# A change to a kernel

A Trainium2 kernel in raw Bass. Each change is traced through the code before it is run; then its result is given, and at the end why.

## The inputs

From the reference program:

~~~python
kernel_name = 'mk_seq_postln_d1_jaxref_r8_438e2a'
~~~

The reference program's inputs, by name, type and shape:

~~~text
L0_attn_x: float32 [4, 1024, 256]
L0_attn_wq: float32 [256, 256]
L0_attn_wk: float32 [256, 256]
L0_attn_wv: float32 [256, 256]
L0_attn_wo: float32 [256, 256]
L0_ffn_w_gate: int8 [256, 1024]
L0_ffn_w_up: int8 [256, 1024]
L0_ffn_w_down: int8 [1024, 256]
L0_ffn_s_gate: float32 [1024]
L0_ffn_s_up: float32 [1024]
L0_ffn_s_down: float32 [256]
~~~

## The kernel

This version passes the check below. Parts that the changes do not touch are left out, as marked.

~~~python
import concourse.bass as bass
from concourse import mybir
from contextlib import ExitStack
def build_attention_ffn_block(nc, x_nat, x_cols, w_qkv, w_out, rope_cos, rope_sin,
                              w_gate, w_up, w_down, s_gate, s_up, s_down, out):
    fp32, fp32r, bf16, i8 = mybir.dt.float32, mybir.dt.float32r, mybir.dt.bfloat16, mybir.dt.int8
    ALU, ACT, AX = mybir.AluOpType, mybir.ActivationFunctionType, mybir.AxisListType
    ds = bass.ds
    P = 128
    TOKENS, C = x_nat.shape
    BATCH = 4
    T = TOKENS // BATCH
    NH, HD = 16, 16
    HALF = HD // 2
    INTER = 4 * w_gate.shape[1]
    KC = C // P
    NB = 512
    CH = NB
    CHUNKS = TOKENS // CH
    TPC = CH // P
    G = 4
    GROUPS = BATCH * NH // G
    GPB = NH // G
    KT = T // P
    QC = T // CH
# ... lines 26 to 31 left out
    OT = INTER // P
# ... lines 33 to 36 left out
    MPC = G * TPC
    MPG = QC * MPC
    EPC = KT * G
    FIRST_T = MPC + 2
    q_parts = nc.dram_tensor("q_parts", [BATCH * C, PARTS, T], bf16).ap()
    k_parts = nc.dram_tensor("k_parts", [BATCH * C, PARTS, T], bf16).ap()
# ... lines 43 to 46 left out
    with ctx:
        def sb_in(stack, name, shape, dt):
            return stack.enter_context(nc.sbuf_tensor(name, shape, dt))
        def sb(name, shape, dt):
            return sb_in(ctx, name, shape, dt)
        def sem(name):
            return ctx.enter_context(nc.semaphore(name))
        v_all = sb("v_all", [P, BATCH, GPB, KT, G * HD], fp32)
        wo_sb = sb("wo_sb", [P, KC, C], fp32)
        wg_sb = sb("wg_sb", [P, KC, INTER], fp32r)
        wu_sb = sb("wu_sb", [P, KC, INTER], fp32r)
        wd_sb = sb("wd_sb", [P, OT, C], fp32r)
# ... lines 59 to 62 left out
        ident_f = sb("ident_f", [P, P], fp32)
        ident_b = sb("ident_b", [P, P], bf16)
        with ExitStack() as late:
            f_hi = [sb_in(late, f"f_hi{s}", [P, OT, CH], fp32r) for s in range(2)]
            f_lo = [sb_in(late, f"f_lo{s}", [P, OT, CH], fp32r) for s in range(2)]
# ... lines 68 to 93 left out
        y_in = sb("y_in", [P, KC, CH], fp32)
        r_in = sb("r_in", [P, KC, CH], fp32)
        x_in = sb("x_in", [P, TPC, C], fp32)
        y_n = sb("y_n", [P, KC, CH], fp32)
        res1 = sb("res1", [P, TPC, C], fp32)
        x1 = [sb(f"x1_{s}", [P, TPC, C], fp32) for s in range(2)]
        x1t_hi = [sb(f"x1t_hi{s}", [P, KC, CH], fp32r) for s in range(2)]
        x1t_lo = [sb(f"x1t_lo{s}", [P, KC, CH], fp32r) for s in range(2)]
        silu = sb("silu", [P, 2, CH], fp32)
        fused = sb("fused", [P, 2, CH], fp32)
        res2 = sb("res2", [P, TPC, C], fp32)
        out_sb = sb("out_sb", [P, TPC, C], fp32)
        st = sb("st", [P, 2, TPC, 6], fp32)
        ln_mean = sb("ln_mean", [P, 2, TPC], fp32)
        ln_diff = sb("ln_diff", [P, 2, TPC], fp32)
        ln_dev = sb("ln_dev", [P, 2, TPC], fp32)
        var_eps = sb("var_eps", [P, 2, TPC], fp32)
        rstd = sb("rstd", [P, 2, TPC], fp32)
        ps = ctx.enter_context(nc.psum_tensor("ps", [P, 8 * NB], fp32))
        bank = [ps[:, b * NB:(b + 1) * NB] for b in range(8)]
        score = bank[0:2]
        mscore = [ps[:, 4 * NB:6 * NB], ps[:, 6 * NB:8 * NB]]
        pv = bank[2]
        mx_t = bank[3].bitcast(bf16)
# ... lines 118 to 125 stand in the diff
        x_loaded = [sem(f"x_loaded{s}") for s in range(2)]
        w_hi_done, w_lo_done = sem("w_hi_done"), sem("w_lo_done")
        x_hi_done, x_lo_done = sem("x_hi_done"), sem("x_lo_done")
        proj_done = sem("proj_done")
        proj_read = [sem(f"proj_read{b}") for b in range(8)]
        rope_terms = [sem(f"rope_terms{s}") for s in range(2)]
# ... lines 132 to 141 left out
        q_loaded = [[sem(f"q_loaded{p}_{qc}") for qc in range(QC)] for p in range(2)]
# ... lines 143 to 145 left out
        mscore_free = [sem(f"mscore_free{k}") for k in range(2)]
        mx_step, mx_split, mx_transposed = sem("mx_step"), sem("mx_split"), sem("mx_transposed")
        mx_copied, shift_loaded = sem("mx_copied"), sem("shift_loaded")
        score_full = sem("score_full")
        exp_done = [sem(f"exp_done{k}") for k in range(2)]
        pv_done, pv_free = sem("pv_done"), sem("pv_free")
        o_stored = [sem(f"o_stored{p}") for p in range(2)]
# ... lines 153 to 159 stand in the diff
        rstd_ready = [sem(f"rstd_ready{k}") for k in range(2)]
        x1_ready = sem("x1_ready")
        b_done, x1t_hi_done, x1t_ready = sem("b_done"), sem("x1t_hi_done"), sem("x1t_ready")
        ffn_cast = sem("ffn_cast")
        g_full, u_full = sem("g_full"), sem("u_full")
        silu_done = [sem(f"silu_done{k}") for k in range(2)]
        fused_done = [sem(f"fused_done{k}") for k in range(2)]
        f_hi_done = sem("f_hi_done")
        f_lo_done = [sem(f"f_lo_done{k}") for k in range(2)]
        d_done, down_read = sem("d_done"), sem("down_read")
        out_ready, out_stored = sem("out_ready"), sem("out_stored")
        START = 1
        from_start = [*proj_read[:2], *proj_read[4:6], *v_copied, *rest_done, *lo_done, *rope_added, *parts_stored,
                      score_full, pv_done, pv_free, *o_stored, *silu_done,
                      *fused_done, d_done, down_read, *f_lo_done, out_stored]
        PARTS_STORE = 16
# ... lines 176 to 182 stand in the diff
        def _(sp):
            def load_x(n, s):
                sp.dma_start(x_raw[:, s, :, :],
                             x_cols.rearrange("(k p) t -> p k t", p=P)[:, :, ds(n * CH, CH)])\
                  .then_inc(x_loaded[s], 16)
            def load_w(n):
# ... lines 189 to 197 left out
            for n, w in enumerate((w_gate, w_up)):
                sp.dma_start(w8_sb[:, n, :].rearrange("p (k o) -> p k o", k=KC),
                             w.rearrange("(k p) o -> p k o", p=P)).then_inc(ffn_loaded, 16)
            sp.dma_start(w8_sb[:, 2, :].rearrange("p (k o) -> p k o", k=OT),
                         w_down.rearrange("(k p) o -> p k o", p=P)).then_inc(ffn_loaded, 16)
            sp.dma_start(wo_sb[:, :, :], w_out.rearrange("(k p) o -> p k o", p=P)).then_inc(ffn_loaded, 16)
            sp.dma_start(sg_sb[:, :], s_gate).then_inc(ffn_loaded, 16)
            sp.dma_start(su_sb[:, :], s_up).then_inc(ffn_loaded, 16)
            sp.dma_start(sd_sb[:, :], s_down.unsqueeze(0).to_broadcast([P, C])).then_inc(ffn_loaded, 16)
# ... lines 207 to 217 left out
            def load_shift(c, rc):
                p, qc = (rc // QC) % 2, rc % QC
                sp.wait_ge(mx_copied, c + 1)
                sp.dma_start(q_stack[p][STACK:SHIFT, qc, :, :].rearrange("a h q -> a (h q)"), mx_rows[:, :])\
                  .then_inc(shift_loaded, 16)
            def phase1(i, last, load_first=False):
                for s in range(2):
                    n = 2 * i + s
                    if not last:
                        sp.wait_ge(x_loaded[0], 16)
# ... lines 228 to 233 left out
                    for a in (1, 0, 3, 2):
                        if last and s == 1 and a == 0:
                            load_shift(0, 0)
                        dst = (q_parts if a < 2 else k_parts)
                        rows = dst[ds(i * C, C), :, s * CH:(s + 1) * CH]\
                            .rearrange("(m j) part t -> j m part t", j=2)[a % 2]
                        sp.wait_ge(x_loaded[0], 16)
                        sp.wait_ge(lo_done[a], START + n + 1)
                        sp.dma_start(rows, parts[:, a, :, :]).then_inc(parts_stored[a], 16)
            with sp.Fori(0, BATCH - 2) as i:
                phase1(i, False)
            for a in range(4):
                sp.wait_ge(parts_stored[a], START + PARTS_STORE * QC)
            phase1(BATCH - 2, False, True)
            phase1(BATCH - 1, True)
            def store_o(i, k):
                c, p, qc = 4 * i + k, k % 2, k % QC
                g = 2 * i + k // QC
                sp.wait_ge(x_loaded[0], 16)
                sp.wait_ge(pv_free, START + c + 1)
                for h in range(G):
                    sp.dma_start(y_raw[ds(g * G * HD + h * HD, HD), qc * CH:(qc + 1) * CH],
                                 o_sb[2 * HD * h:2 * HD * h + HD, p, :]).then_inc(o_stored[p], 16)
                sp.dma_start(row_sums[ds(g * G, G), qc * CH:(qc + 1) * CH],
                             o_sb[HD:P:2 * HD, p, :]).then_inc(o_stored[p], 16)
# ... lines 259 to 273 stand in the diff
                      .then_inc(y_loaded, 16)
                    sp.dma_start(r_in[:, k, :],
# ... lines 276 to 295 stand in the diff
                    sp.wait_ge(score_full, START + 2 * QC * EPC * i + QC * EPC)
                    load_k(2 * i + 2, 0)
# ... lines 298 to 342 stand in the diff
                p, rg = (r // MPG) % 2, r % MPG
                qc, h, qt = rg // MPC, (rg % MPC) // TPC, rg % TPC
                if half == 0:
                    pe.wait_ge(mscore_free[r % 2], MPG * i + r // 2)
                ins = nc.tensor.matmul(mscore[r % 2][:, half * NB:(half + 1) * NB],
                                       q_stack[p][0:STACK, qc, h, qt * P:(qt + 1) * P],
                                       k_stack[p][0:STACK, h, half * NB:(half + 1) * NB],
                                       start=True, stop=True)
                if half == 1:
                    ins.then_inc(mscore_full, 1)
            def transpose_max(c, dst):
                pe.wait_ge(mx_split, c + 1)
                pe.wait_ge(mx_copied, c)
                nc.tensor.transpose(dst[:, 0:P], mx_parts[:, :], ident_b[:, :]).then_inc(mx_transposed, 1)
            def first_maxima(r):
# ... lines 358 to 361 left out
                if r == FIRST_T + 1:
                    pe.wait_ge(mx_copied, 1)
                for half in range(2):
                    max_scores(0, r, half)
                if r == FIRST_T:
                    pe.wait_ge(mscore_free[(r - 1) % 2], (r + 1) // 2)
                    transpose_max(0, first_mx_t)
            def phase1(i, maxima=(None, None)):
                for s in range(2):
                    n = 2 * i + s
                    first = maxima[s]
                    pe.wait_ge(x_lo_done, n + 1)
                    for b in range(8):
                        if b in (0, 3, 4):
                            pe.wait_ge(w_lo_done, (0, 3, 4).index(b) + 1)
# ... lines 377 to 381 left out
                        passes = [(w, x, k) for w, x in w_x for k in range(KC)]
                        if b % 4 < 3:
                            cols = slice((3 * (b // 4) + b % 4) * P, (3 * (b // 4) + b % 4 + 1) * P)
                            for m, (w, x, k) in enumerate(passes):
                                ins = nc.tensor.matmul(p1_bank[b], w[:, k, cols], x[:, k, :],
                                                       start=(m == 0), stop=(m == len(passes) - 1))
                        else:
                            for t in range(2):
                                tile = slice((2 * (b // 4) + t) * P, (2 * (b // 4) + t + 1) * P)
                                for m, (w, x, k) in enumerate(passes):
                                    ins = nc.tensor.matmul(p1_bank[b][:, t * C:(t + 1) * C], x[:, k, tile],
                                                           w[:, k, 6 * P:8 * P],
                                                           start=(m == 0), stop=(m == len(passes) - 1))
                        ins.then_inc(proj_done, 1)
                        if first is not None:
                            first_maxima(first + b)
            with pe.Fori(0, BATCH - 2) as i:
                phase1(i)
            pe.wait_ge(consts_done, 2)
            phase1(BATCH - 2, (None, 0))
            phase1(BATCH - 1, (LEAD // 3, 2 * LEAD // 3))
            def scores(t, rt, h):
                p, qc, kt = (rt // (QC * KT)) % 2, (rt // KT) % QC, rt % KT
# ... lines 405 to 408 left out
            def times_v(t, rt):
                p, kt = (rt // (QC * KT)) % 2, rt % KT
                for k in range(2):
                    pe.wait_ge(exp_done[k], 2 * (t + 1))
                for h in range(G):
                    ins = nc.tensor.matmul(pv[2 * HD * h:2 * HD * (h + 1), :], v_ones[p][:, kt, h, :],
                                           probs[:, rt % 2, h, :], start=(kt == 0), stop=(kt == KT - 1),
                                           skip_group_check=True)
                ins.then_inc(pv_done, 1)
# ... lines 418 to 423 stand in the diff
            def phase2(i, last):
                for j in range(STEPS):
                    t = STEPS * i + j
                    if (j + 1) == QC * KT:
                        pe.wait_ge(ones_done, 4)
                    if (j + 1) % KT == 0 and not (last and j == STEPS - 1):
                        pe.wait_ge(shift_loaded, SHIFT_LOAD * (4 * i + (j + 1) // KT + 1))
                    r = 2 * j + LEAD
                    ahead = not (last and r >= 2 * MPG)
                    behind = not (last and j == STEPS - 1)
                    if ahead and r % MPC == 0:
                        p, qc = (r // MPG) % 2, (r // MPC) % QC
                        if qc == 0:
                            pe.wait_ge(k_loaded[p], STACK_LOAD * (i + 1 + (r // MPG) // 2))
                        pe.wait_ge(q_loaded[p][qc], STACK_LOAD * (i + 1 + (r // MPG) // 2))
                    for h, halves in enumerate((((0, 0),), ((0, 1), (1, 0)), ((1, 1),), ())):
                        if behind:
                            scores(t + 1, j + 1, h)
                        if ahead:
                            for u, half in halves:
                                max_scores(i, r + u, half)
                    if j % KT == 0:
                        pe.wait_ge(pv_free, START + 4 * i + j // KT)
# ... lines 447 to 518 stand in the diff
            for s in range(2):
                phase3(CHUNKS - 2 + s, s, 1 - s)
        @block.scalar
        def _(act):
            def x_high(n, i, s):
                act.wait_ge(x_loaded[s], 16 * (i + 1))
                nc.scalar.activation(x_hi[s][:, :, :], x_raw[:, s, :, :], ACT.Copy).then_inc(x_hi_done, 1)
            x_high(0, 0, 0)
            for n in range(3):
                act.wait_ge(w_loaded[n], 16)
                nc.scalar.activation(w_hi[:, :, w_piece[n]], w_raw[:, :, w_piece[n]], ACT.Copy)\
                  .then_inc(w_hi_done, 1)
            x_high(1, 0, 1)
            def phase1(i, last):
                for s in range(2):
                    n = 2 * i + s
                    def high_plain(side):
# ... lines 536 to 538 left out
                        nc.scalar.activation(parts[:, a, 0, :], p1_bank[b], ACT.Copy).then_inc(hi_done[a], 1)
# ... lines 540 to 545 left out
                    def copy_v(v):
                        act.wait_ge(proj_done, 8 * n + 4 * (v + 1))
                        for t in range(2):
                            ins = nc.scalar.activation(
                                v_all[:, ds(i, 1), :, s * TPC + 2 * v + t, :].rearrange("p a g d -> p (a g) d"),
                                p1_bank[4 * v + 3][:, t * C:(t + 1) * C].rearrange("p (g d) -> p g d", g=GPB), ACT.Copy)
                        ins.then_inc(v_copied[v], 1)
                    def middle(a):
                        act.wait_ge(rest_done[a], START + n + 1)
                        nc.scalar.activation(parts[:, a, 1, :], rest[:, a, :], ACT.Copy).then_inc(mid_done[a], 1)
# ... lines 556 to 565 left out
                    if not last:
                        act.wait_ge(proj_done, 8 * n + 8)
                        x_high(n + 2, i + 1, s)
            with act.Fori(0, BATCH - 1) as i:
                phase1(i, False)
            phase1(BATCH - 1, True)
            def exps(t, rt):
                for h in range(G):
# ... lines 574 to 579 stand in the diff
                    t = STEPS * i + j
# ... lines 581 to 586 stand in the diff
                        act.wait_ge(o_stored[k % 2], START + O_STORE * (2 * i + k // 2))
                        nc.scalar.activation(o_sb[:, k % 2, :], pv, ACT.Copy).then_inc(pv_free, 1)
# ... lines 589 to 598 stand in the diff
                nc.scalar.activation(silu[:, o % 2, :], g_ps[o % 2], ACT.Silu, scale=sg_sb[:, o:o + 1])\
                  .then_inc(silu_done[o % 2], 1)
# ... lines 601 to 637 stand in the diff
            for n in range(3):
                dve.wait_ge(w_hi_done, n + 1)
                nc.vector.tensor_tensor(w_lo[:, :, w_piece[n]], w_raw[:, :, w_piece[n]],
                                        w_hi[:, :, w_piece[n]].bitcast(fp32), ALU.subtract).then_inc(w_lo_done, 1)
                if n == 0:
                    nc.vector.memset(v_ones[0][:, :, :, :], 1.0).then_inc(ones_done, 1)
            dve.wait_ge(tables_loaded, 32)
            def row_max(i, r):
                dve.wait_ge(mscore_full, 2 * MPG * i + r + 1)
                nc.vector.tensor_reduce(out=mx[:, (r // MPC) % 2, r % MPC:r % MPC + 1], in_=mscore[r % 2],
                                        axis=AX.X, op=ALU.max).then_inc(mscore_free[r % 2], 1)
            def split_max(c, rc):
                m = mx[:, rc % 2, :]
                for k in range(2):
                    dve.wait_ge(mscore_free[k], MPC // 2 * (c + 1))
# ... lines 653 to 661 left out
            def copy_rows(c, src):
                dve.wait_ge(mx_transposed, c + 1)
                dve.wait_ge(shift_loaded, SHIFT_LOAD * c)
                nc.vector.tensor_copy(mx_rows[:, :], src[0:PARTS * MPC, 0:P]).then_inc(mx_copied, 1)
            def phase1(i, maxima=(None, None)):
                for s in range(2):
                    n = 2 * i + s
                    cols = slice(s * CH, (s + 1) * CH)
# ... lines 670 to 677 left out
                    def take_rest(a):
                        dve.wait_ge(hi_done[a], n + 1)
                        dve.wait_ge(lo_done[a], START + n)
                        src = p1_bank[4 * (a // 2) + 2] if a % 2 else roped[:, a // 2, :]
# ... lines 682 to 705 left out
            with dve.Fori(0, BATCH - 2) as i:
                phase1(i)
            nc.vector.memset(mx_parts[:, PARTS * MPC:P], 0.0)
            phase1(BATCH - 2, (None, 0))
            phase1(BATCH - 1, (LEAD // 3, 2 * LEAD // 3))
            def invert(b):
                dve.wait_ge(sums_loaded[b // 3], 16 * (3 if b < 3 else 1))
                nc.vector.reciprocal(sums_sb[:, b, :], sums_sb[:, b, :]).then_inc(rinv_done, 1)
            def phase2(i, last):
                for j in range(STEPS):
                    for r in (2 * j + LEAD, 2 * j + LEAD + 1):
                        if not (last and r >= 2 * MPG):
                            row_max(i, r)
                    if not (last and j // KT == STEPS // KT - 1):
                        if j % KT == 3:
# ... lines 721 to 728 stand in the diff
            def moments(m, k, step, steps, src):
                def stepped(ins, at):
                    ins.then_inc(ln_step[k], 1)
                    dve.wait_ge(ln_step[k], steps * m + step + at)
                for t in range(TPC):
                    ins = nc.vector.bn_stats(st[:, k, t, :], src[:, t, :])
                stepped(ins, 1)
# ... lines 736 to 740 left out
                nc.vector.tensor_scalar(ln_dev[:, k, :], ln_dev[:, k, :], 1.0 / C, EPS, ALU.mult, ALU.add)
# ... lines 742 to 744 left out
                  .then_inc(var_ready[k], 1)
            def normalise(m, k, src, dst, done):
                dve.wait_ge(rstd_ready[k], m + 1)
                for t in range(TPC):
                    ins = nc.vector.tensor_scalar(dst[:, t, :], src[:, t, :], ln_mean[:, k, t:t + 1],
# ... lines 750 to 770 stand in the diff
                dve.wait_ge(u_full, OT * n + o + 1)
                dve.wait_ge(silu_done[o % 2], START + OT // 2 * n + o // 2 + 1)
                dve.wait_ge(f_lo_done[o % 2], START + OT // 2 * n + o // 2)
# ... lines 774 to 811 stand in the diff
            for s in range(2):
                phase3(CHUNKS - 2 + s, s, 1 - s)
        @block.gpsimd
        def _(pool):
            for count in from_start:
                pool.sem_inc(count, START)
            nc.gpsimd.memset(ident_f[:, :], 0.0).then_inc(ident0, 1)
# ... lines 819 to 821 left out
            nc.gpsimd.affine_select(out=ident_f[:, :], in_=ident_f[:, :], compare_op=ALU.not_equal, fill=1.0,
# ... lines 823 to 831 left out
            def phase1(i, last):
# ... lines 833 to 855 left out
            pool.wait_ge(lo_done[2], START + CHUNKS)
# ... lines 857 to 861 left out
            for v in range(2):
                pool.wait_ge(v_copied[v], START + QC)
# ... lines 864 to 870 left out
            pool.wait_ge(ffn_loaded, 16 * 7)
            for w, n, k in ((wg_sb, 0, KC), (wu_sb, 1, KC), (wd_sb, 2, OT)):
                nc.gpsimd.tensor_copy(w[:, :, :], w8_sb[:, n, :].bitcast(i8).rearrange("p (k o) -> p k o", k=k))\
                  .then_inc(ffn_cast, 1)
            def phase2(i, last):
# ... lines 876 to 878 left out
                place_v(g, g // GPB, g % GPB, 1)
                if not last:
# ... lines 881 to 883 left out
                    place_v(g, g // GPB, g % GPB, 0)
# ... lines 885 to 888 left out
            def norm_y(m):
                pool.wait_ge(y_loaded, Y_LOAD * (m + 1))
                pool.wait_ge(a_done, m)
                nc.gpsimd.tensor_tensor(y_n[:, :, :], y_in[:, :, :], r_in[:, :, :], ALU.mult).then_inc(y_normed, 1)
            def root(m, k):
                pool.wait_ge(var_ready[k], m + 1)
                nc.gpsimd.tensor_tensor(rstd[:, k, :], var_eps[:, k, :], neg_half[:, :], ALU.pow)\
                  .then_inc(rstd_ready[k], 1)
            def fused_low(n, s, tiles):
                for o in tiles:
                    pool.wait_ge(f_hi_done, OT * n + o + 1)
                    nc.gpsimd.tensor_tensor(f_lo[s][:, o, :], fused[:, o % 2, :],
                                            f_hi[s][:, o, :].bitcast(fp32), ALU.subtract)\
# ... lines 902 to 920 stand in the diff
            for s in range(2):
                phase3(CHUNKS - 2 + s, s, 1 - s)
def kernel(**inputs):
    import numpy as np
    import concourse.bacc as bacc
    from concourse import mybir
    from concourse.bass_utils import run_bass_kernel_spmd
    HEADS, HD, HALF, T = 16, 16, 8, 1024
    x = np.asarray(inputs["L0_attn_x"])
    B, _, C = x.shape
    x_nat = np.ascontiguousarray(x.reshape(B * T, C))
# ... lines 932 to 966 left out
~~~

## The check

Each version is built for the chip and then run in the instruction-level simulator with its race detector on. The run must end, and the outputs must be finite and agree with the reference within bounds. A version can fail by a data race, a semaphore race, a deadlock, NaN or inf, wrong values, a read of memory that it has not written, or a refusal by the build. The simulator fills memory that was never written with NaN and refuses most reads of bytes that still belong to an earlier tile.

## Change 1, to the kernel above

~~~diff
--- before.py
+++ after.py
@@ -118,8 +118,9 @@
         p1_bank = [bank[b % 4] for b in range(8)]
         first_mx_t = bank[4 + 2 * ((FIRST_T + 1) % 2)].bitcast(bf16)
         mx_part = [mx_parts[:, k * MPC:(k + 1) * MPC] for k in range(PARTS)]
-        ad_ps = ps[:, 0:2 * NB]
-        b_ps = ps[:, 2 * NB:4 * NB]
+        down_ps = ps[:, 0:2 * NB]
+        attn_ps = ps[:, 2 * NB:4 * NB]
+        attn0_ps, x1t0_ps = mscore[1], mscore[0]
         g_ps, u_ps = [bank[4], bank[6]], [bank[5], bank[7]]
         w_loaded = [sem(f"w_loaded{n}") for n in range(3)]
         tables_loaded, ffn_loaded = sem("tables_loaded"), sem("ffn_loaded")
@@ -153,7 +154,7 @@
         sums_loaded = [sem(f"sums_loaded{k}") for k in range(2)]
         rinv_stored = [sem(f"rinv_stored{k}") for k in range(2)]
         rinv_done = sem("rinv_done")
-        y_loaded, y_normed = sem("y_loaded"), sem("y_normed")
+        y_loaded, x_in_loaded, y_normed = sem("y_loaded"), sem("x_in_loaded"), sem("y_normed")
         a_done, attn_read = sem("a_done"), sem("attn_read")
         ln_step = [sem(f"ln_step{k}") for k in range(2)]
         var_ready = [sem(f"var_ready{k}") for k in range(2)]
@@ -176,7 +177,9 @@
         STACK_LOAD = 16 * NT
         SHIFT_LOAD = 16
         O_STORE = 16 * (G + 1)
-        Y_LOAD = 16 * (KC + KC + 1)
+        Y_LOAD = 16 * (KC + KC)
+        INVERT_STEPS = (4, 5, 6)
+        ATTN0_STEP, X1T0_STEP = 22, 28
         w_piece = [slice(0, 3 * P), slice(6 * P, 8 * P), slice(3 * P, 6 * P)]
         block = ctx.enter_context(nc.Block())
         @block.sync
@@ -259,15 +262,16 @@
             load_q(1, 1, 0)
             for a in range(4):
                 sp.wait_ge(parts_stored[a], START + PARTS_STORE * CHUNKS)
-            def invert_sums(batch, count):
-                for b in range(batch, batch + count):
+            def load_sums(batches):
+                for b in batches:
                     sp.dma_start(sums_sb[:, b, :], row_sums[b * NH:(b + 1) * NH, :]
                                  .rearrange("r (a t) -> (r a) t", a=P // NH)).then_inc(sums_loaded[b // 3], 16)
-                sp.wait_ge(rinv_done, batch + count)
-                for b in range(batch, batch + count):
+            def store_rinv(batches):
+                sp.wait_ge(rinv_done, batches[-1] + 1)
+                for b in batches:
                     sp.dma_start(row_rinv[b * NH:(b + 1) * NH, :].rearrange("r (a t) -> (r a) t", a=P // NH),
                                  sums_sb[:, b, :]).then_inc(rinv_stored[b // 3], 16)
-            def load_chunk(n):
+            def load_y(n):
                 b, cols = n // 2, (n % 2) * CH
                 for k in range(KC):
                     sp.dma_start(y_in[:, k, :], y_raw[ds(b * C + k * P, P), ds(cols, CH)])\
@@ -276,20 +280,31 @@
                                  row_rinv[ds(b * NH + k * (P // HD), P // HD), ds(cols, CH)]
                                  .unsqueeze(1).to_broadcast([P // HD, HD, CH]))\
                       .then_inc(y_loaded, 16)
+            def load_x_in(n):
                 sp.dma_start(x_in[:, :, :],
                              x_nat[ds(n * CH, CH), :].rearrange("(t p) c -> p t c", p=P))\
-                  .then_inc(y_loaded, 16)
+                  .then_inc(x_in_loaded, 16)
             def phase2(i, last):
                 sp.wait_ge(x_loaded[0], 16)
                 sp.wait_ge(score_full, START + 2 * QC * EPC * i)
                 load_k(2 * i + 1, 1)
                 load_q(2 * i + 1, 1, 1)
+                if last:
+                    for p in range(2):
+                        sp.wait_ge(o_stored[p], START + O_STORE * 3 * GPB)
+                    load_sums(range(3))
                 load_shift(4 * i + 1, 1)
+                if last:
+                    store_rinv(range(3))
                 if not last:
                     sp.wait_ge(x_loaded[0], 16)
                     sp.wait_ge(score_full, START + 2 * QC * EPC * i + EPC)
                     load_q(2 * i + 2, 0, 0)
                 store_o(i, 0)
+                if last:
+                    sp.wait_ge(rinv_stored[0], 16 * 3)
+                    load_y(0)
+                    load_x_in(0)
                 load_shift(4 * i + 2, 2)
                 if not last:
                     sp.wait_ge(x_loaded[0], 16)
@@ -298,45 +313,31 @@
                     load_q(2 * i + 2, 0, 1)
                 store_o(i, 1)
                 load_shift(4 * i + 3, 3)
-                if last:
-                    for p in range(2):
-                        sp.wait_ge(o_stored[p], START + O_STORE * 3 * GPB)
-                    invert_sums(0, 3)
                 store_o(i, 2)
                 if not last:
                     sp.wait_ge(x_loaded[0], 16)
                     sp.wait_ge(score_full, START + 2 * QC * EPC * i + (QC + 1) * EPC)
                     load_q(2 * i + 3, 1, 0)
                     load_shift(4 * i + 4, 4)
-                else:
-                    sp.wait_ge(rinv_stored[0], 16 * 3)
-                    load_chunk(0)
                 store_o(i, 3)
             with sp.Fori(0, BODIES - 1) as i:
                 phase2(i, False)
             phase2(BODIES - 1, True)
-            sp.wait_ge(y_normed, 1)
-            sp.wait_ge(attn_read, 1)
-            load_chunk(1)
+            def load_next(m):
+                sp.wait_ge(x_loaded[0], 16)
+                sp.wait_ge(y_normed, m)
+                load_y(m)
+                sp.wait_ge(x_loaded[0], 16)
+                sp.wait_ge(attn_read, m)
+                load_x_in(m)
+            load_next(1)
             for p in range(2):
                 sp.wait_ge(o_stored[p], START + O_STORE * GROUPS)
-            invert_sums(3, 1)
+            load_sums([BATCH - 1])
+            store_rinv([BATCH - 1])
             sp.wait_ge(rinv_stored[1], 16)
-            def phase3(n):
-                if not (isinstance(n, int) and n + 2 >= CHUNKS):
-                    sp.wait_ge(x_loaded[0], 16)
-                    sp.wait_ge(y_normed, n + 2)
-                    sp.wait_ge(attn_read, n + 2)
-                    load_chunk(n + 2)
-                sp.wait_ge(x_loaded[0], 16)
-                sp.wait_ge(out_ready, TPC * (n + 1))
-                sp.dma_start(out[ds(n * CH, CH), :].rearrange("(t p) c -> p t c", p=P), out_sb[:, :, :])\
-                  .then_inc(out_stored, 16)
             with sp.Fori(0, CHUNKS - 2) as n:
-                phase3(n)
-            for n in (CHUNKS - 2, CHUNKS - 1):
-                phase3(n)
-            sp.wait_ge(out_stored, START + 16 * CHUNKS)
+                load_next(n + 2)
         @block.tensor
         def _(pe):
             def max_scores(i, r, half):
@@ -418,6 +419,20 @@
             for b in range(8):
                 pe.wait_ge(proj_read[b], START + CHUNKS)
             pe.wait_ge(ones_done, 2)
+            def attn_out(m, dst):
+                pe.wait_ge(y_normed, m + 1)
+                for t in range(TPC):
+                    for k in range(KC):
+                        ins = nc.tensor.matmul(dst[:, t * C:(t + 1) * C], y_n[:, k, t * P:(t + 1) * P],
+                                               wo_sb[:, k, :], start=(k == 0), stop=(k == KC - 1))
+                ins.then_inc(a_done, 1)
+            def transpose_x1(m, s, dst):
+                pe.wait_ge(x1_ready, m + 1)
+                for k in range(KC):
+                    for t in range(TPC):
+                        ins = nc.tensor.transpose(dst[:, k * CH + t * P:k * CH + (t + 1) * P],
+                                                  x1[s][:, t, k * P:(k + 1) * P], ident_f[:, :])
+                ins.then_inc(b_done, 1)
             pe.wait_ge(shift_loaded, SHIFT_LOAD)
             for h in range(G):
                 scores(0, 0, h)
@@ -447,72 +462,92 @@
                     if j % (QC * KT) == 0:
                         pe.wait_ge(v_ready, 2 * i + j // (QC * KT) + 1)
                     times_v(t, j)
+                    if last and j == ATTN0_STEP:
+                        for k in range(2):
+                            pe.wait_ge(mscore_free[k], GROUPS * MPG // 2)
+                        attn_out(0, attn0_ps)
+                    if last and j == X1T0_STEP:
+                        transpose_x1(0, 0, x1t0_ps)
                     if j % KT == 4 and not (last and j == STEPS - 4):
                         transpose_max(4 * i + j // KT + 1, mx_t)
             with pe.Fori(0, BODIES - 1) as i:
                 phase2(i, False)
             phase2(BODIES - 1, True)
+            pe.wait_ge(ffn_cast, 3)
+            pe.wait_ge(ffn_loaded, 16 * 7)
+            def gate_up(n, s, o):
+                cols = slice(o * P, (o + 1) * P)
+                g_free = lambda: pe.wait_ge(silu_done[o % 2], START + OT // 2 * n + o // 2)
+                u_free = lambda: pe.wait_ge(fused_done[o % 2], START + OT // 2 * n + o // 2)
+                def product(acc, w, high):
+                    x = x1t_hi[s] if high else x1t_lo[s]
+                    for k in range(KC):
+                        ins = nc.tensor.matmul(acc, w[:, k, cols], x[:, k, :],
+                                               start=(high and k == 0), stop=(not high and k == KC - 1))
+                    return ins
+                if o == 0:
+                    pe.wait_ge(x1t_hi_done, n + 1)
+                    g_free()
+                    product(g_ps[0], wg_sb, True)
+                    u_free()
+                    product(u_ps[0], wu_sb, True)
+                    pe.wait_ge(x1t_ready, n + 1)
+                    product(g_ps[0], wg_sb, False).then_inc(g_full, 1)
+                    product(u_ps[0], wu_sb, False).then_inc(u_full, 1)
+                else:
+                    g_free()
+                    product(g_ps[o % 2], wg_sb, True)
+                    product(g_ps[o % 2], wg_sb, False).then_inc(g_full, 1)
+                    u_free()
+                    product(u_ps[o % 2], wu_sb, True)
+                    product(u_ps[o % 2], wu_sb, False).then_inc(u_full, 1)
+            def down(n, s, t):
+                if t == 0:
+                    pe.wait_ge(down_read, START + n)
+                    pe.wait_ge(f_hi_done, OT * (n + 1))
+                for o in range(OT):
+                    nc.tensor.matmul(down_ps[:, t * C:(t + 1) * C], f_hi[s][:, o, t * P:(t + 1) * P],
+                                     wd_sb[:, o, :], start=(o == 0), stop=False)
+                if t == 0:
+                    for k in range(2):
+                        pe.wait_ge(f_lo_done[k], START + OT // 2 * (n + 1))
+                for o in range(OT):
+                    ins = nc.tensor.matmul(down_ps[:, t * C:(t + 1) * C], f_lo[s][:, o, t * P:(t + 1) * P],
+                                           wd_sb[:, o, :], start=False, stop=(o == OT - 1))
+                if t == TPC - 1:
+                    ins.then_inc(d_done, 1)
+            gate_up(0, 0, 0)
+            gate_up(0, 0, 1)
+            def phase3(n, s, left, first=False):
+                if not first:
+                    down(n, s, 0)
+                if left > 0:
+                    gate_up(n + 1, 1 - s, 2)
+                if not first:
+                    down(n, s, 1)
+                if left > 0:
+                    gate_up(n + 1, 1 - s, 3)
+                if not first:
+                    down(n, s, 2)
+                if left > 1:
+                    attn_out(n + 2, attn_ps)
+                if not first:
+                    down(n, s, 3)
+                if left > 0:
+                    for o in (4, 5, 6):
+                        gate_up(n + 1, 1 - s, o)
+                if left > 1:
+                    transpose_x1(n + 2, s, attn_ps)
+                if left > 0:
+                    gate_up(n + 1, 1 - s, 7)
+                if left > 1:
+                    gate_up(n + 2, s, 0)
+                    gate_up(n + 2, s, 1)
+            pe.wait_ge(pv_free, START + GROUPS * QC)
+            pe.wait_ge(mx_copied, GROUPS * QC)
             for k in range(2):
                 pe.wait_ge(exp_done[k], GROUPS * QC * EPC // 2)
-                pe.wait_ge(mscore_free[k], GROUPS * MPG // 2)
-            pe.wait_ge(pv_free, START + GROUPS * QC)
-            pe.wait_ge(mx_copied, GROUPS * QC)
-            pe.wait_ge(ffn_cast, 3)
-            def attn_out(m):
-                pe.wait_ge(y_normed, m + 1)
-                for t in range(TPC):
-                    for k in range(KC):
-                        ins = nc.tensor.matmul(ad_ps[:, t * C:(t + 1) * C], y_n[:, k, t * P:(t + 1) * P],
-                                               wo_sb[:, k, :], start=(k == 0), stop=(k == KC - 1))
-                ins.then_inc(a_done, 1)
-            def transpose_x1(m, s):
-                pe.wait_ge(x1_ready, m + 1)
-                for k in range(KC):
-                    for t in range(TPC):
-                        ins = nc.tensor.transpose(b_ps[:, k * CH + t * P:k * CH + (t + 1) * P],
-                                                  x1[s][:, t, k * P:(k + 1) * P], ident_f[:, :])
-                ins.then_inc(b_done, 1)
-            def gate_up(n, s, tiles):
-                for o in tiles:
-                    if o == 0:
-                        pe.wait_ge(x1t_ready, n + 1)
-                    cols = slice(o * P, (o + 1) * P)
-                    for acc, w, freed, full in ((g_ps[o % 2], wg_sb, silu_done[o % 2], g_full),
-                                                (u_ps[o % 2], wu_sb, fused_done[o % 2], u_full)):
-                        pe.wait_ge(freed, START + OT // 2 * n + o // 2)
-                        passes = [(x[s], k) for x in (x1t_hi, x1t_lo) for k in range(KC)]
-                        for m, (x, k) in enumerate(passes):
-                            ins = nc.tensor.matmul(acc, w[:, k, cols], x[:, k, :],
-                                                   start=(m == 0), stop=(m == len(passes) - 1))
-                        ins.then_inc(full, 1)
-            def down(n, s):
-                for k in range(2):
-                    pe.wait_ge(f_lo_done[k], START + OT // 2 * (n + 1))
-                for t in range(TPC):
-                    passes = [(f[s], o) for f in (f_hi, f_lo) for o in range(OT)]
-                    for m, (f, o) in enumerate(passes):
-                        ins = nc.tensor.matmul(ad_ps[:, t * C:(t + 1) * C], f[:, o, t * P:(t + 1) * P],
-                                               wd_sb[:, o, :], start=(m == 0), stop=(m == len(passes) - 1))
-                ins.then_inc(d_done, 1)
-            attn_out(0)
-            transpose_x1(0, 0)
-            gate_up(0, 0, (0, 1, 2, 3))
-            pe.wait_ge(attn_read, 1)
-            attn_out(1)
-            def phase3(n, s, left):
-                gate_up(n, s, (4, 5, 6))
-                if left > 0:
-                    transpose_x1(n + 1, 1 - s)
-                gate_up(n, s, (7,))
-                if left > 0:
-                    gate_up(n + 1, 1 - s, (0, 1))
-                pe.wait_ge(attn_read, n + 2 if left > 0 else n + 1)
-                down(n, s)
-                if left > 0:
-                    gate_up(n + 1, 1 - s, (2, 3))
-                if left > 1:
-                    pe.wait_ge(down_read, START + n + 1)
-                    attn_out(n + 2)
+            phase3(-1, 1, CHUNKS, True)
             with pe.Fori(0, CHUNKS // 2 - 1) as i:
                 for s in range(2):
                     phase3(2 * i + s, s, 2)
@@ -574,6 +609,10 @@
                     act.wait_ge(score_full, START + G * t + h + 1)
                     nc.scalar.activation(probs[:, rt % 2, h, :], score[h % 2], ACT.Exp, scale=SCALE)\
                       .then_inc(exp_done[h % 2], 1)
+            def x1t_high(m, s, src):
+                act.wait_ge(b_done, m + 1)
+                nc.scalar.activation(x1t_hi[s][:, :, :], src.rearrange("p (k t) -> p k t", k=KC), ACT.Copy)\
+                  .then_inc(x1t_hi_done, 1)
             exps(0, 0)
             def phase2(i, last):
                 for j in range(STEPS):
@@ -581,6 +620,8 @@
                     if not (last and j == STEPS - 1):
                         act.wait_ge(pv_done, START + t)
                         exps(t + 1, j + 1)
+                    if last and j == X1T0_STEP + 1:
+                        x1t_high(0, 0, x1t0_ps)
                     if j % KT == KT - 1:
                         k = j // KT
                         act.wait_ge(pv_done, START + t + 1)
@@ -589,10 +630,6 @@
             with act.Fori(0, BODIES - 1) as i:
                 phase2(i, False)
             phase2(BODIES - 1, True)
-            def x1t_high(m, s):
-                act.wait_ge(b_done, m + 1)
-                nc.scalar.activation(x1t_hi[s][:, :, :], b_ps.rearrange("p (k t) -> p k t", k=KC), ACT.Copy)\
-                  .then_inc(x1t_hi_done, 1)
             def silu_gate(n, o):
                 act.wait_ge(g_full, OT * n + o + 1)
                 act.wait_ge(fused_done[o % 2], START + OT // 2 * n + o // 2)
@@ -601,37 +638,43 @@
             def fused_high(n, s, o):
                 act.wait_ge(fused_done[o % 2], START + OT // 2 * n + o // 2 + 1)
                 nc.scalar.activation(f_hi[s][:, o, :], fused[:, o % 2, :], ACT.Copy).then_inc(f_hi_done, 1)
-            def first_half(n, s):
-                silu_gate(n, 0)
-                silu_gate(n, 1)
-                fused_high(n, s, 0)
-                silu_gate(n, 2)
-                fused_high(n, s, 1)
-                silu_gate(n, 3)
-                fused_high(n, s, 2)
-                fused_high(n, s, 3)
+            def store_out(n):
+                act.wait_ge(ffn_loaded, 16 * 7)
+                act.wait_ge(out_ready, TPC * (n + 1))
+                act.dma_start(out[ds(n * CH, CH), :].rearrange("(t p) c -> p t c", p=P), out_sb[:, :, :])\
+                  .then_inc(out_stored, 16)
             act.wait_ge(ffn_loaded, 16 * 7)
-            x1t_high(0, 0)
-            first_half(0, 0)
-            def phase3(n, s, left):
-                silu_gate(n, 4)
-                silu_gate(n, 5)
-                fused_high(n, s, 4)
-                silu_gate(n, 6)
-                fused_high(n, s, 5)
-                if left > 0:
-                    x1t_high(n + 1, 1 - s)
-                fused_high(n, s, 6)
-                silu_gate(n, 7)
-                fused_high(n, s, 7)
-                if left > 0:
-                    act.wait_ge(d_done, START + n)
-                    first_half(n + 1, 1 - s)
+            for o in (0, 1):
+                silu_gate(0, o)
+                fused_high(0, 0, o)
+            def phase3(n, s, left, first=False):
+                if left > 0:
+                    for o in (2, 3, 4):
+                        silu_gate(n + 1, o)
+                        fused_high(n + 1, 1 - s, o)
+                    silu_gate(n + 1, 5)
+                    silu_gate(n + 1, 6)
+                    fused_high(n + 1, 1 - s, 5)
+                if left > 1:
+                    x1t_high(n + 2, s, attn_ps)
+                if left > 0:
+                    fused_high(n + 1, 1 - s, 6)
+                    silu_gate(n + 1, 7)
+                    fused_high(n + 1, 1 - s, 7)
+                if left > 1:
+                    act.wait_ge(d_done, START + n + 1)
+                    for o in (0, 1):
+                        silu_gate(n + 2, o)
+                        fused_high(n + 2, s, o)
+                if not first:
+                    store_out(n)
+            phase3(-1, 1, CHUNKS, True)
             with act.Fori(0, CHUNKS // 2 - 1) as i:
                 for s in range(2):
                     phase3(2 * i + s, s, 2)
             for s in range(2):
                 phase3(CHUNKS - 2 + s, s, 1 - s)
+            act.wait_ge(out_stored, START + 16 * CHUNKS)
         @block.vector
         def _(dve):
             nc.vector.memset(k_stack[0][STACK:SHIFT, :, :], 1.0).then_inc(ones_done, 1)
@@ -721,8 +764,8 @@
                             split_max(4 * i + j // KT + 1, j // KT + 1)
                         if j % KT == 4:
                             copy_rows(4 * i + j // KT + 1, mx_t)
-                    if last and j in (20, 22, 24):
-                        invert(j // 2 - 10)
+                    if last and j in INVERT_STEPS:
+                        invert(INVERT_STEPS.index(j))
             with dve.Fori(0, BODIES - 1) as i:
                 phase2(i, False)
             phase2(BODIES - 1, True)
@@ -750,21 +793,23 @@
                                                   rstd[:, k, t:t + 1], ALU.subtract, ALU.mult)
                     if k == 1 or t == TPC - 1:
                         ins.then_inc(done, 1)
-            def moments1(m):
+            def moments1(m, src=attn_ps):
                 dve.wait_ge(a_done, m + 1)
-                dve.wait_ge(y_loaded, Y_LOAD * (m + 1))
-                nc.vector.tensor_tensor(res1[:, :, :], ad_ps.rearrange("p (t c) -> p t c", c=C), x_in[:, :, :],
+                dve.wait_ge(x_in_loaded, 16 * (m + 1))
+                nc.vector.tensor_tensor(res1[:, :, :], src.rearrange("p (t c) -> p t c", c=C), x_in[:, :, :],
                                         ALU.add).then_inc(attn_read, 1)
                 dve.wait_ge(attn_read, m + 1)
                 moments(m, 0, 0, 3, res1)
-            def moments2(m, s):
+            def scale_down(m):
                 dve.wait_ge(d_done, START + m + 1)
-                nc.vector.tensor_tensor(res2[:, :, :], ad_ps.rearrange("p (t c) -> p t c", c=C),
+                nc.vector.tensor_tensor(res2[:, :, :], down_ps.rearrange("p (t c) -> p t c", c=C),
                                         sd_sb[:, :].unsqueeze(1).to_broadcast([P, TPC, C]), ALU.mult)\
                   .then_inc(down_read, 1)
+            def add_x1(m, s):
                 dve.wait_ge(down_read, START + m + 1)
                 nc.vector.tensor_tensor(res2[:, :, :], res2[:, :, :], x1[s][:, :, :], ALU.add)\
                   .then_inc(ln_step[1], 1)
+            def moments2(m):
                 dve.wait_ge(ln_step[1], 4 * m + 1)
                 moments(m, 1, 1, 4, res2)
             def fuse(n, o):
@@ -774,38 +819,49 @@
                 nc.vector.scalar_tensor_tensor(out=fused[:, o % 2, :], in0=u_ps[o % 2], scalar=su_sb[:, o:o + 1],
                                                in1=silu[:, o % 2, :], op0=ALU.mult, op1=ALU.mult)\
                   .then_inc(fused_done[o % 2], 1)
-            def x1t_low(m, s):
+            def x1t_low(m, s, src=attn_ps):
                 dve.wait_ge(x1t_hi_done, m + 1)
-                nc.vector.tensor_tensor(x1t_lo[s][:, :, :], b_ps.rearrange("p (k t) -> p k t", k=KC),
+                nc.vector.tensor_tensor(x1t_lo[s][:, :, :], src.rearrange("p (k t) -> p k t", k=KC),
                                         x1t_hi[s][:, :, :].bitcast(fp32), ALU.subtract).then_inc(x1t_ready, 1)
             dve.wait_ge(ffn_loaded, 16 * 7)
-            moments1(0)
+            moments1(0, attn0_ps)
             normalise(0, 0, res1, x1[0], x1_ready)
-            x1t_low(0, 0)
-            for o in range(OT // 2):
-                fuse(0, o)
-            invert(3)
-            def phase3(n, s, left):
-                if left > 0:
-                    moments1(n + 1)
-                fuse(n, 4)
-                if left > 0:
-                    normalise(n + 1, 0, res1, x1[1 - s], x1_ready)
-                fuse(n, 5)
-                fuse(n, 6)
-                if left > 0:
-                    x1t_low(n + 1, 1 - s)
-                fuse(n, 7)
-                if left > 0:
-                    fuse(n + 1, 0)
-                    fuse(n + 1, 1)
-                moments2(n, s)
+            x1t_low(0, 0, x1t0_ps)
+            fuse(0, 0)
+            fuse(0, 1)
+            def phase3(n, s, left, first=False):
                 if left > 0:
                     fuse(n + 1, 2)
-                dve.wait_ge(out_stored, START + 16 * n)
-                normalise(n, 1, res2, out_sb, out_ready)
-                if left > 0:
                     fuse(n + 1, 3)
+                if left > 1:
+                    moments1(n + 2)
+                if not first:
+                    scale_down(n)
+                if left > 0:
+                    fuse(n + 1, 4)
+                if not first:
+                    add_x1(n, s)
+                if left > 1:
+                    dve.wait_ge(ln_step[1], 4 * n + 1) if not first else None
+                    normalise(n + 2, 0, res1, x1[s], x1_ready)
+                if left > 0:
+                    fuse(n + 1, 5)
+                    fuse(n + 1, 6)
+                if left > 1:
+                    x1t_low(n + 2, s)
+                if left > 0:
+                    fuse(n + 1, 7)
+                if first:
+                    invert(BATCH - 1)
+                else:
+                    moments2(n)
+                if left > 1:
+                    fuse(n + 2, 0)
+                    fuse(n + 2, 1)
+                if not first:
+                    dve.wait_ge(out_stored, START + 16 * n)
+                    normalise(n, 1, res2, out_sb, out_ready)
+            phase3(-1, 1, CHUNKS, True)
             with dve.Fori(0, CHUNKS // 2 - 1) as i:
                 for s in range(2):
                     phase3(2 * i + s, s, 2)
@@ -902,19 +958,21 @@
                       .then_inc(f_lo_done[o % 2], 1)
             norm_y(0)
             root(0, 0)
-            norm_y(1)
-            fused_low(0, 0, (0, 1, 2, 3))
-            def phase3(n, s, left):
-                if left > 0:
-                    root(n + 1, 0)
-                fused_low(n, s, (4, 5, 6, 7))
+            fused_low(0, 0, (0, 1))
+            def phase3(n, s, left, first=False):
                 if left > 1:
                     norm_y(n + 2)
                 if left > 0:
-                    fused_low(n + 1, 1 - s, (0, 1))
-                root(n, 1)
-                if left > 0:
                     fused_low(n + 1, 1 - s, (2, 3))
+                if left > 1:
+                    root(n + 2, 0)
+                if left > 0:
+                    fused_low(n + 1, 1 - s, (4, 5, 6, 7))
+                if not first:
+                    root(n, 1)
+                if left > 1:
+                    fused_low(n + 2, s, (0, 1))
+            phase3(-1, 1, CHUNKS, True)
             with pool.Fori(0, CHUNKS // 2 - 1) as i:
                 for s in range(2):
                     phase3(2 * i + s, s, 2)
~~~

### Trace

**Step 1. The diff in order.**
- Names: `ad_ps` becomes `down_ps` (banks 0-1) and `b_ps` becomes `attn_ps` (banks 2-3). New are `attn0_ps = mscore[1]` and `x1t0_ps = mscore[0]`. `g_ps` and `u_ps` are unchanged.
- Semaphores: `x_in_loaded` is split off `y_loaded`, and `Y_LOAD` becomes 16*(KC+KC). `INVERT_STEPS`, `ATTN0_STEP` = 22 and `X1T0_STEP` = 28 are added.
- SP: `load_sums`/`store_rinv`, `load_y`/`load_x_in` and `load_next` appear. The last phase2 body loads sums and chunk 0 earlier, and output stores leave SP.
- PE: `attn_out` and `transpose_x1` take a destination and run for chunk 0 inside the last body. `gate_up` is split into high and low products, `down` goes per tile, and the end-of-attention waits move after two `gate_up` calls.
- ACT: `x1t_high` runs at j = 29 of the last body, `store_out` moves here, and phase3 is reordered.
- DVE: inverts at j = 4, 5, 6; `moments2` is split three ways; phase3 is reordered, with `src` parameters.
- Pool: phase3 is reordered.

**Step 2. Sizes.** `y_in` is [P, KC, CH], and `p1_bank[b][:, t*C:(t+1)*C]` with two tiles per 512-wide bank gives C = 256 and KC = 2. T = 1024, so KT = 8, QC = 2, TPC = 4, CHUNKS = 8, GROUPS = 16, MPC = 16 and MPG = 32. The definitions of STEPS, BODIES and LEAD are left out. `4 * i + j // KT` and `2 * i + k // QC` imply 32 steps and 8 bodies. The eight maxima per chunk at starts 0, LEAD//3 and 2*LEAD//3 imply LEAD = 24.

**Step 3. Does SP's earlier sums work block in the last body (i = 7)?** The wait is `o_stored[p] >= START + O_STORE * 12`. Seven bodies store 14 times per parity. ACT waits for all earlier stores of a parity before refilling `o_sb`, and `store_o` waits for `pv_free`, so store 13 is not issued before store 12 has landed. That threshold cannot be met by mixed increments. `load_sums(range(3))` gives 48 on `sums_loaded[0]`, matching `16 * 3` in `invert`. SP then issues `load_shift(29, 1)`, which needs DVE `copy_rows(29)` at j = 4, placed before `invert(0)` in the same trip. `store_rinv` waits for 3, reached at j = 6. The row maxima there use r up to 37; r = 32 needs `k_loaded[1]`, from `load_k(15, 1)` already issued at the head of the body. No cycle forms.

**Step 4. Can chunk 0's attention projection run at j = 22?** Maxima are ahead while 2j + 24 < 64, so the last ones are at j = 19. PE waits `mscore_free[k] >= 256`, which is 512 rows over two parities, so banks 4-7 are free. `y_normed` needs `y_loaded` of 64 (four DMAs), issued after `store_o(7, 0)`, which needs ACT at j = 7. Pool reaches `norm_y(0)` after its own last body, whose waits are partly left out. DVE's last printed phase2 work is `copy_rows(31)` at j = 20, before PE's trip 22. Then `moments1(0, attn0_ps)` waits `a_done` 1 and `x_in_loaded` 16, and `normalise` gives `x1_ready`. PE's j = 28 transposition can therefore proceed. ACT at j = 29 waits `b_done` 1, and PE needs no ACT work beyond that point to supply it.

**Step 5. Who touches banks 4 and 5 after the transposition?** The writer at j = 28 is `transpose_x1(0, 0, x1t0_ps)`. `mscore[0]` is `ps[:, 4 * NB:6 * NB]`, banks 4 and 5. There are two readers:
- ACT `x1t_high(0, 0, x1t0_ps)`, which increments `x1t_hi_done`.
- DVE `x1t_low(0, 0, x1t0_ps)`, which waits `dve.wait_ge(x1t_hi_done, m + 1)`, reads both banks, and increments `x1t_ready`.

Which banks does the first gate product write? `g_ps, u_ps = [bank[4], bank[6]], [bank[5], bank[7]]`, so `g_ps[0]` is bank 4 and `u_ps[0]` is bank 5. These are the same two banks.

**Step 6. What orders that write after DVE's read?** In `gate_up(0, 0, 0)`, PE does `pe.wait_ge(x1t_hi_done, n + 1)`, value 1. Then `g_free()` waits `silu_done[0] >= START + 0`, met by Pool's initial increment. `product(g_ps[0], wg_sb, True)` then writes bank 4 with `start` set. `u_free()` waits `fused_done[0] >= START`, likewise met at once, and `product(u_ps[0], wu_sb, True)` writes bank 5. Only afterwards comes `pe.wait_ge(x1t_ready, n + 1)`.

So `x1t_hi_done` = 1 releases both DVE's read of banks 4-5 and PE's overwrite of them.

**Step 7. Is there an indirect order?** PE between j = 28 and `gate_up` waits on `exp_done`, `pv_free`, `ffn_cast` and `ffn_loaded`. The ACT signals come from exps and output copies; ACT's waits after `x1t_high` are on `score_full`, `pv_done` and `o_stored`, none fed by DVE's `x1t_low`. `ffn_cast` comes from Pool before its phase2. `mscore_free` and `mx_copied` end before DVE's chunk 0 work. The old code waited for `x1t_ready` before any product and had its transposes in banks 2-3. No path remains from the end of `x1t_low` to PE's first high product.

The PSUM page of the Trainium skill says a TensorE write and a VectorE access to one bank and quadrant at once raise a collision, and that wrong data can result. Here even the same bytes are involved.

**Step 8. Is the same pattern safe for later chunks?** For n ≥ 1, `x1t_low` reads `attn_ps`, banks 2-3, and the products write 4-7, so the early high product is harmless. `attn_out(n + 3, attn_ps)` comes after `gate_up(n + 2, s, 0)` waited for `x1t_ready`. `transpose_x1` waits `x1_ready`, which follows `attn_read`. For chunk 0, `gate_up(0, 0, 1)` writes banks 6-7 after `x1_ready`, so the read of `attn0_ps` is closed.

**Step 9. The rest, briefly.** `down(n, s, 0)` waits `down_read` START + n and the first `down` follows the `exp_done` wait, which closes banks 0-1. `attn_out(1, attn_ps)` follows the `pv_free` and `mx_copied` waits, closing banks 2-3. `res2` is rewritten by `scale_down(n)` after `normalise` of n - 1 on the same engine, with later semaphore waits between. `store_out` waits for four increments of `out_ready` per chunk. No build rule is visibly broken: matmul outputs stay within a bank, and Pool touches no PSUM.

**Step 10. Weighing.** No deadlock is found on the way. The unordered pair in banks 4-5 exists on every schedule, whatever the timing, and a race detector should meet it at the first FFN product, before outputs are compared. Wrong values could follow but come later. The forecast is a data race between DVE's `x1t_low(0, 0, x1t0_ps)` and PE's first high products.

Verdict before the run: it fails with a data race (chance of passing: 5 in 100).

### Result

The version failed with a data race.

~~~text
PsumBankConflict: PSUM bank conflict (core 0): PE WRITE(ps) and the earlier DVE READ(ps) both use PSUM bank 4, partitions 0-31, and nothing orders them: the earlier instruction is DVE instruction #762 and engine PE is only synchronized with DVE instructions through #761.
Prior Instruction I-5669 : DVE TensorTensor wait:S[x1t_hi_done]>=1 out=[dt.float32r@x1t_lo0_set:[[1024, 128], [1, 1024]]] in=[dt.float32@ps_set+2048:[[4096, 128], [1, 1024]], dt.float32@x1t_hi0_set:[[1024, 128], [1, 1024]]] op=AluOpType.subtract  update:S[x1t_ready]++1
Current Instruction I-2728 :  PE Matmult wait:S[silu_done0]>=1 out=[dt.float32@ps_set+2048:[[4096, 128], [1, 512]]] in=[dt.float32r@x1t_hi0_set:[[1024, 128], [1, 512]], dt.float32r@wg_sb_set:[[2048, 128], [1, 128]]] start_tensor_calc=True stop_tensor_calc=False tile_size=(128, 128) tile_position=(0, 0) 
~~~

## Trying a fix

Steps 5 and 6 of the trace found this fault. The PE Matmult with `wait:S[silu_done0]>=1` is the first high product into bank 4; DVE instruction #762, which increments `x1t_ready`, is `x1t_low(0, 0, x1t0_ps)`. PE must wait for that increment before its first product.

~~~diff
--- before.py
+++ after.py
@@ -517,4 +517,5 @@
                 if t == TPC - 1:
                     ins.then_inc(d_done, 1)
+            pe.wait_ge(x1t_ready, 1)
             gate_up(0, 0, 0)
             gate_up(0, 0, 1)
~~~

The new wait places both first products, into banks 4 and 5, after DVE's subtraction. That subtraction needs only `x1t_high(0, 0, x1t0_ps)` and earlier work, none of it behind this PE wait, so no cycle arises. Later chunks transpose into banks 2-3 and keep their early high products. No count changes. The remaining risk is a hidden fault in the reordered `phase3` or in buffers whose layout is left out; the printed orders there look closed. Chance of passing: 87 in 100.

The patched version failed with a data race.

~~~text
RaceCondition: Single-core race (core 0)
WRITE(res2) without proper synchronization with prior op READ(res2) which is DVE instruction #1062, but this WRITE is only synchronized with DVE instructions through #1061.
Prior Instruction I-6072 : DVE TensorScalarPtr wait:S[rstd_ready1]>=7 out=[dt.float32@out_sb_set:[[1024, 128], [1, 256]]] in=[dt.float32@res2_set:[[1024, 128], [1, 256]], dt.float32@ln_mean_set+4:[[8, 128], [1, 1]], dt.float32@rstd_set+4:[[8, 128], [1, 1]]] op0=AluOpType.subtract reverse0=False op1=AluOpType.mult reverse1=False apply_transpose=False is_tensor_scalar_addr=False is_scalar_tensor_tensor=False is_tensor_tensor_scan=False negate_second_output=False  update:S[out_ready]++1
[cut]
~~~

### A second try, on top of the first

The bank conflict is gone; the run now meets a second fault that it hid. The prior op waits `rstd_ready1` >= 7, so it is the first instruction of `normalise(6, 1, res2, out_sb, out_ready)`, DVE #1062. The message is cut before the current instruction; by the code it is `scale_down(7)`, the next write of `res2`. For n up to 6, `fuse(n + 1, 2)` waits for a silu that ACT issues after `store_out(n - 1)`, which waits `out_ready`. At n = 7 `left` is 0 and no `fuse` runs, while `d_done` rests on work before `store_out(6)`. The reordering, with stores moved to ACT and the multiplication put first, left that gap. `scale_down(m)` has to wait for all TPC * m increments of `out_ready`. The same wait covers `ln_mean[:, 1]`, which `moments2(7)` rewrites.

~~~diff
--- before.py
+++ after.py
@@ -803,4 +803,5 @@
                 moments(m, 0, 0, 3, res1)
             def scale_down(m):
+                dve.wait_ge(out_ready, TPC * m)
                 dve.wait_ge(d_done, START + m + 1)
                 nc.vector.tensor_tensor(res2[:, :, :], down_ps.rearrange("p (t c) -> p t c", c=C),
~~~

Each of the four `normalise` instructions with k = 1 increments `out_ready`, so TPC * m means that chunks 0 to m - 1 are fully read. Those instructions stand earlier in DVE's own order, so the wait cannot deadlock, and at m = 0 it asks for zero. Later increments come from DVE after the wait and are safe. What remains is only the tail of chunk 7, where another order lost with the `fuse` calls could show; none is seen in print. Chance of passing: 88 in 100.

The patched version passed the check.

The run confirms that both reported pairs are ordered; the patched version was not run on a chip. The patch cures both faults. It gives up the early high products of `gate_up(0, 0, 0)` only. The added wait on `x1t_ready` is needed because `x1t0_ps` is `mscore[0]`. By the printed code, swapping the two halves would be another mend, since `gate_up(0, 0, 1)` stands behind the printed `x1t_ready` wait.

## Why change 1 failed

A PSUM region may be overwritten only after its last reader. An early signal from the first reader is enough only where the new write goes elsewhere, as for later chunks. The PSUM page of the Trainium skill agrees with the first message's rule: a TensorE write and a VectorE access to one bank and quadrant must not coincide. A chip is exposed too, to a collision or to overwritten x1 values.

The second rule is the check's: a rewrite of `res2` needs a wait that covers the last read, on the same engine too. Before the change, `fuse(7, 3)` and the later ones stood after `normalise(6, ...)`, and `down(7, ...)` waited for their `f_lo_done`, so `d_done` carried that order. The change puts all of chunk 7's `fuse` calls before `normalise(6, ...)`. That opened the gap. Try 2 also names the stores moved to ACT and the multiplication put first, but neither made it: at n = 6 it is `store_out(5)` on ACT that carries the order, and at n = 7 nothing else stands before the multiplication.

The trace in hindsight. The forecast was right. Step 6 decided it by setting the `x1t_hi_done` and `silu_done` waits against the later `x1t_ready` wait, and step 7 found no indirect order. One detail of step 7 is false: it lists `pv_free` among PE's waits between j = 28 and `gate_up`, but the printed waits on it are at `j % KT == 0`, last at j = 24, and after the two `gate_up` calls. The conclusion of the step does not depend on it.

Step 9 is wrong on `res2`. It relies on "later semaphore waits between", but in the last `phase3` the only wait between `normalise(6, ...)` and `scale_down(7)` is on `d_done`, which does not cover that read. The run of try 1 reported this race, and the patched version, with `dve.wait_ge(out_ready, TPC * m)` there, passed. Try 1's remark that the printed orders in `phase3` look closed is wrong for the same reason. Steps 2 and 4 rest partly on left-out definitions and Pool lines, and the values 24, 32 and 8 agree with the printed arithmetic.

To carry over. When a wait for a finished buffer is split so that a PE write into PSUM may start on an earlier signal, check each PSUM bank and quadrant that the write touches, for the peeled first chunk too: every earlier reader of that bank and quadrant must have finished before the write. Readers of other banks do not hold it back. When a loop's work is reordered, check the peeled last chunk too, where the calls that carried an order may be absent.
